# Quantised feed-forward, causal rotary attention, projection and second feed-forward block

A Trainium2 kernel in raw Bass, and a series of changes to it. Each change is traced through the code, then its result is given.

The kernel unpacks three four-bit weights, then applies a half-weighted gated feed-forward layer, causal attention over 16 quads of heads, an output projection and a second feed-forward layer to 2048 tokens of 512 channels. Weights and normalised activations are split into F32R high and low parts, and a product is accumulated in PSUM from three products of those parts. In each phase the engines run separate programs inside an `nc.Block`, and semaphores raised when instructions complete order them over small rings of SBUF and PSUM buffers. In attention the tensor engine interleaves each `unit` of raw scores for the next quad, whose row maxima the vector engine reduces and the sync engine writes into `qs`, with the `scores` and `values` of the current quad, between which the scalar engine takes the exponentials.

## The inputs

The reference program's inputs, by name, type and shape:

~~~text
L0_attn_x: float32 [2, 1024, 512]
L0_attn_wq: float32 [512, 512]
L0_attn_wk: float32 [512, 512]
L0_attn_wv: float32 [512, 512]
L0_attn_wo: float32 [512, 512]
L0_ffn_w1: int32 [5504, 64]
L0_ffn_s1: float32 [11008]
L0_ffn_w2: int32 [5504, 64]
L0_ffn_s2: float32 [11008]
L0_ffn_w3: int32 [5504, 64]
L0_ffn_s3: float32 [11008]
~~~

## The kernel

This version passes the check below. Parts that the changes do not touch are left out, as marked.

~~~python
from contextlib import ExitStack
import numpy as np
import concourse.bass as bass
from concourse import mybir
F32 = mybir.dt.float32
F32R = mybir.dt.float32r
BF16 = mybir.dt.bfloat16
I32 = mybir.dt.int32
ALU = mybir.AluOpType
ACT = mybir.ActivationFunctionType
AX = mybir.AxisListType
P = 128
B, T, C = 2, 1024, 512
TOK = B * T
H, D = 32, 16
HID = 1376
GROUP = 64
KC = C // P
HT = -(-HID // P)
HLAST = HID - (HT - 1) * P
TILES = TOK // P
CHUNK = 512
CT = CHUNK // P
NCH = TOK // CHUNK
EPS = 1e-5
SCALE = D ** -0.5
NEG = -1e30
QUADS = B * H // 4
QT = T // P
ONES = D + 1
HALF = T // 2
def hidden_rows(ht):
    return P if ht < HT - 1 else HLAST
def wait_alone(eng, sem, value, sure, least):
    value = eng.to_reg(value)
    eng.wait_ge(sure, least)
    eng.wait_ge(sem, value)
def parts_of_product(high_a, low_a, high_b, low_b):
    return ((high_a, high_b), (high_a, low_b), (low_a, high_b))
def weights_phase(nc, d, k):
# ... lines 41 to 45 left out
    RPP = 4 * HT
    R2 = HID * C // (2 * GROUP) // P
    BANKS = 6
    with ExitStack() as ctx:
        sb = lambda n, s, t: ctx.enter_context(nc.sbuf_tensor(n, s, t))
        sem = lambda n: ctx.enter_context(nc.semaphore(n))
        packed = [sb(f"packed{i}", [P, RPP, GROUP], I32) for i in range(2)]
        scales = [sb(f"scales{i}", [P, RPP, 2], F32) for i in range(3)]
        deq = [sb(f"deq{i}", [P, RPP, 2, GROUP], F32) for i in range(2)]
        XR = 2
        xs = [sb(f"xs{i}", [P, C], F32) for i in range(XR)]
        whole = [sb(f"whole{i}", [P, 4, P], F32) for i in range(2)]
        turned = [ctx.enter_context(nc.psum_tensor(f"wt{i}", [P, 4, P], F32)) for i in range(BANKS)]
        packed_in = [sem(f"w_packed_in{i}") for i in range(3)]
        unpacked = sem("w_unpacked")
# ... lines 61 to 65 left out
        cleared = sem("w_cleared")
        turned_ok = sem("w_turned")
        high_ok = sem("w_high")
        whole_ok = sem("w_whole")
        low_ok = sem("w_low")
        odd_low_ok = sem("w_odd_low")
        ident_ok = sem("w_ident")
        ident_z = sem("w_ident_zero")
        table_ok = sem("w_table_ok")
        x_in = [sem(f"w_x_in{i}") for i in range(XR)]
        x_seen = sem("w_x_seen")
        var_ok = sem("w_var")
        std_ok = sem("w_std")
        rope_in = sem("w_rope_in")
        def scaled_groups(w, s):
            rows = RPP if w < 2 else R2
            out = deq[w % 2][:, 0:rows, s, :]
            return out.bitcast(I32), scales[w][:, 0:rows, s:s + 1].broadcast_to([P, rows, GROUP]), out
        def source(w, g):
            flat = deq[w % 2][:, :, :, :].rearrange("p r s c -> p (r s c)")
            if w < 2:
                n = hidden_rows(g)
                return [flat[0:n, g * C + c * P:g * C + (c + 1) * P] for c in range(KC)], P, n
            n = hidden_rows(g)
            return [flat[:, b * HID + g * P:b * HID + g * P + n] for b in range(4)], n, P
        def target(w, g, part):
            if w < 2:
                return part[:, :, g * P:g * P + hidden_rows(g)]
            return part[0:hidden_rows(g), g, :].rearrange("h (p b) -> h b p", b=4)
        def bank(w, g):
            _, rows, cols = source(w, g)
            return turned[(w * HT + g) % BANKS][0:rows, :, 0:cols]
        def banks(w, odd):
            return [(w * HT + g, w, g) for g in range(HT) if (w * HT + g) % 2 == odd]
        def whole_of(n, w, g):
            _, rows, cols = source(w, g)
            return whole[n // 2 % 2][0:rows, :, 0:cols]
        with nc.Block() as block:
            @block.sync
            def _(sp):
                def load_x(first, end):
                    for t in range(first, end):
                        if t >= XR:
                            sp.wait_ge(x_seen, t - XR + 1)
                        sp.dma_start(xs[t % XR][:, :], d["x"][t * P:(t + 1) * P, :]).then_inc(x_in[t % XR], 16)
                for w, (name, _, _) in enumerate(packs):
                    src, sc = d[name], d["s" + name[1]]
                    if w >= 2:
# ... lines 114 to 131 left out
                                     src.rearrange("(p r) c -> p (r c)", p=P)).then_inc(packed_in[w], 16)
                        sp.dma_start(scales[w][:, 0:R2, :].rearrange("p r s -> p (r s)"),
                                     sc.rearrange("(p g) -> p g", p=P)).then_inc(packed_in[w], 16)
                load_x(0, TILES)
            @block.gpsimd
            def _(pool):
                for w in range(2):
                    pool.memset(packed[w][:, 4 * (HT - 1):RPP, :], 0).then_inc(cleared, 1)
                    pool.memset(scales[w][:, 4 * (HT - 1):RPP, :], 0.0).then_inc(cleared, 1)
                pool.memset(k.ident[:, :], 0.0).then_inc(ident_z, 1)
                pool.memset(k.table_in[:, :], 1.0).then_inc(table_ok, 1)
                pool.wait_ge(ident_z, 1)
                pool.affine_select(out=k.ident[:, :], in_=k.ident[:, :], compare_op=ALU.not_equal, fill=1.0,
                                   base=0, pattern=[[-1, P]], channel_multiplier=1).then_inc(ident_ok, 1)
                pool.dma_start(k.rope[:, :, :], d["rope"]).then_inc(rope_in, 16)
                def scale(w):
                    pool.wait_ge(odd_float_ok, w + 1)
                    _, by, out = scaled_groups(w, 1)
                    nc.gpsimd.tensor_tensor(out, out, by, ALU.mult).then_inc(odd_ok, 1)
                def low_parts(w):
                    for n, w, g in banks(w, 1):
                        pool.wait_ge(whole_ok, n // 2 + 1)
                        nc.gpsimd.tensor_tensor(target(w, g, packs[w][2]), whole_of(n, w, g),
                                                target(w, g, packs[w][1]).bitcast(F32),
                                                ALU.subtract).then_inc(odd_low_ok, 1)
                scale(0)
                scale(1)
                low_parts(0)
                scale(2)
                low_parts(1)
                low_parts(2)
                pool.wait_ge(rope_in, 16)
            @block.vector
            def _(dve):
                steps = [0]
                def unpack(w):
                    src, bits = packed[w % 2][:, :, :], deq[w % 2][:, :, :, :].bitcast(I32)
                    high_bits, low_bits = bits[:, :, 0, :], bits[:, :, 1, :]
                    even_bits, by, out = scaled_groups(w, 0)
                    dve.wait_ge(packed_in[w], 64 if w < 2 else 32)
                    if w >= 2:
                        dve.wait_ge(turned_ok, (w - 1) * HT)
                    nc.vector.tensor_scalar(low_bits, src, 28, 28, ALU.logical_shift_left, ALU.arith_shift_right
                                            ).then_inc(odd_bits_ok, 1)
                    nc.vector.tensor_scalar(high_bits, src, 4, None, ALU.arith_shift_right).then_inc(unpacked, 1)
# ... lines 177 to 179 left out
                def see():
                    t = seen[0]
                    if t < TILES:
                        dve.wait_ge(x_in[t % XR], 16 * (t // XR + 1))
                        nc.vector.bn_stats(k.stats[:, t, :], xs[t % XR][:, :]).then_inc(x_seen, 1)
                        seen[0] += 1
                def low_parts(w):
                    for n, w, g in banks(w, 0):
                        for _ in range(2):
                            see()
                        dve.wait_ge(high_ok, n + 1)
                        nc.vector.tensor_tensor(target(w, g, packs[w][2]), bank(w, g),
                                                target(w, g, packs[w][1]).bitcast(F32),
                                                ALU.subtract).then_inc(low_ok, 1)
                unpack(0)
                unpack(1)
                low_parts(0)
                unpack(2)
                low_parts(1)
                dve.wait_ge(x_seen, TILES)
                layernorm_factors(nc, dve, k, step, var_ok, std_ok)
                low_parts(2)
            @block.scalar
            def _(act):
                act.wait_ge(table_ok, 1)
                load_function_table(nc, k, ACT.Sqrt)
                def to_float(w):
                    act.wait_ge(odd_bits_ok, w + 1)
                    bits, _, out = scaled_groups(w, 1)
                    nc.scalar.activation(out, bits, ACT.Copy).then_inc(odd_float_ok, 1)
                def high_parts(w):
                    for g in range(HT):
                        act.wait_ge(turned_ok, w * HT + g + 1)
                        n = w * HT + g
                        nc.scalar.activation(target(w, g, packs[w][1]), bank(w, g), ACT.Copy).then_inc(high_ok, 1)
                        if n % 2 == 1:
                            if n // 2 >= 2:
                                act.wait_ge(odd_low_ok, n // 2 - 1)
                            nc.scalar.activation(whole_of(n, w, g), bank(w, g), ACT.Copy).then_inc(whole_ok, 1)
                to_float(0)
                to_float(1)
                high_parts(0)
                to_float(2)
                high_parts(1)
                act.wait_ge(var_ok, 1)
                nc.scalar.activation(k.std[:, :], k.var[:, :], ACT.Sqrt).then_inc(std_ok, 1)
                high_parts(2)
            @block.tensor
            def _(pe):
                pe.wait_ge(ident_ok, 1)
                for w in range(3):
                    pe.wait_ge(even_ok, w + 1)
                    pe.wait_ge(odd_ok, w + 1)
                    for g in range(HT):
                        n = w * HT + g
                        if n >= BANKS:
                            pe.wait_ge(whole_ok if n % 2 else low_ok, (n - BANKS) // 2 + 1)
                        blocks, rows, cols = source(w, g)
                        for b, blk in enumerate(blocks):
                            at = turned[n % BANKS][0:rows, b, 0:cols]
                            last = nc.tensor.transpose(at, blk, k.ident[0:blk.shape[0], 0:blk.shape[0]])
                        last.then_inc(turned_ok, 1)
def load_function_table(nc, k, function):
    nc.scalar.activation(k.table_out[:, :], k.table_in[:, :], function)
# ... lines 244 to 253 left out
def ffn_phase(nc, k, src, dst, tag, stats):
    with ExitStack() as ctx:
        sb = lambda n, s, t: ctx.enter_context(nc.sbuf_tensor(tag + n, s, t))
        ps = lambda n, s: ctx.enter_context(nc.psum_tensor(tag + n, s, F32))
        sem = lambda n: ctx.enter_context(nc.semaphore(tag + n))
# ... lines 259 to 286 left out
        w2_moved = sem("w2_moved")
        def rows(n):
            return src[bass.ds((n & (TILES - 1)) * P, P), :] if not isinstance(n, int) else src[n * P:(n + 1) * P, :]
        with nc.Block() as block:
            @block.sync
            def _(sp):
                for t in range(2):
                    sp.dma_start(xr[t][:, :], rows(t)).then_inc(x_in[t], 16)
                for t in range(2):
                    sp.dma_start(res[t][:, :], rows(t + 2)).then_inc(r_in[t], 16)
                for t in range(2):
                    sp.wait_ge(xn_ok, t + 3)
                    sp.dma_start(res[t][:, :], rows(t)).then_inc(r_in[t], 16)
                def load_next(c, t):
                    wait_alone(sp, xt_ok, c * CT + CT + t - 1, x_in[0], 16)
                    sp.dma_start(xr[t % 2][:, :], rows(c * CT + CT + t)).then_inc(x_in[t % 2], 16)
                def store(c, t):
                    wait_alone(sp, stat_ok, c * CT + t + 1, x_in[0], 16)
                    sp.dma_start(dst[bass.ds((c * CT + t) * P, P), :], res[t % 2][:, :]).then_inc(stored[t % 2], 16)
                def load_residual(c, t):
                    wait_alone(sp, stored[t % 2], c * 32 + (t // 2 + 1) * 16, x_in[0], 16)
                    sp.dma_start(res[t % 2][:, :], rows(c * CT + t + 2)).then_inc(r_in[t % 2], 16)
                with sp.Fori(0, NCH) as c:
                    load_next(c, 0)
                    load_next(c, 1)
                    load_next(c, 2)
                    store(c, 0)
                    load_residual(c, 0)
                    load_next(c, 3)
                    for t in range(1, CT):
                        store(c, t)
                        load_residual(c, t)
                for i in range(2):
                    sp.wait_ge(stored[i], 16 * TILES // 2)
                    sp.wait_ge(r_in[i], 16 * (TILES // 2 + 2))
                    sp.wait_ge(x_in[i], 16 * (TILES + 2) // 2)
            @block.vector
            def _(dve):
                def normalise(n, t, k_in, source=xr, arrived=x_in):
                    dve.wait_ge(arrived[t % 2], k_in)
                    at = (n & (TILES - 1)) if not isinstance(n, int) else n
                    nc.vector.tensor_scalar(xr[t % 2][:, :], source[t % 2][:, :], k.mean[:, bass.ds(at, 1)],
                                            k.rstd[:, bass.ds(at, 1)], ALU.subtract, ALU.mult).then_inc(xn_ok, 1)
                def low_part(n, t):
                    dve.wait_ge(xh_ok, n + 1)
                    at = slice(t * P, (t + 1) * P)
                    nc.vector.tensor_tensor(xnl[:, :, at], pt[t % 2][:, :, :], xnh[:, :, at].bitcast(F32),
                                            ALU.subtract).then_inc(xl_ok, 1)
                for t in range(2):
                    normalise(t, t, 16)
                for t in range(CT):
                    low_part(t, t)
                    if t < 2:
                        normalise(t + 2, t, 16, res, r_in)
                with dve.Fori(0, NCH) as c:
                    for ht in range(HT):
                        n = hidden_rows(ht)
# ... lines 344 to 347 left out
                                                ALU.mult).then_inc(g_ok, 1)
                        if ht in (4, 6):
                            t = (ht - 4) // 2
                            normalise(c * CT + CT + t, t, c * 32 + 32)
                    for t in range(CT):
                        low_part(c * CT + CT + t, t)
                        if t < 2:
                            normalise(c * CT + CT + t + 2, t, c * 32 + 48)
                        dve.wait_ge(y_ok, c * CT + t + 1)
                        dve.wait_ge(r_in[t % 2], c * 32 + (t // 2 + 2) * 16)
                        nc.vector.scalar_tensor_tensor(out=res[t % 2][:, :], in0=py[t % 2][:, :], scalar=0.5,
                                                       in1=res[t % 2][:, :], op0=ALU.mult,
                                                       op1=ALU.add).then_inc(out_ok, 1)
                        dve.wait_ge(out_ok, c * CT + t + 1)
                        if stats:
                            nc.vector.bn_stats(k.stats[:, bass.ds(c * CT + t, 1), :].rearrange("p a s -> p (a s)"),
                                               res[t % 2][:, :]).then_inc(stat_ok, 1)
                        else:
                            dve.sem_inc(stat_ok, 1)
# ... lines 367 to 370 left out
            def _(act):
                def high_part(n, t):
                    act.wait_ge(xt_ok, n + 1)
                    if isinstance(n, int) and n >= 2:
                        act.wait_ge(xl_ok, n - 1)
                    nc.scalar.activation(xnh[:, :, t * P:(t + 1) * P], pt[t % 2][:, :, :], ACT.Copy).then_inc(xh_ok, 1)
                load_function_table(nc, k, ACT.Silu)
                for t in range(CT):
                    high_part(t, t)
                with act.Fori(0, NCH) as c:
                    for ht in range(HT):
                        n = hidden_rows(ht)
                        act.wait_ge(ab_ok, c * HT + ht + 1)
                        if ht >= 2:
                            act.wait_ge(g_ok, c * HT + ht - 1)
                        nc.scalar.activation(sa[ht % 2][0:n, :], pa[ht % 2][0:n, :], ACT.Silu).then_inc(sa_ok, 1)
                        act.wait_ge(g_ok, c * HT + ht + 1)
                        nc.scalar.activation(gh[0:n, ht, :], g32[ht % 2][0:n, :], ACT.Copy).then_inc(gh_ok, 1)
                    for t in range(CT):
                        high_part(c * CT + CT + t, t)
                if stats:
                    act.wait_ge(var_ok, 1)
                    nc.scalar.activation(k.std[:, :], k.var[:, :], ACT.Sqrt).then_inc(std_ok, 1)
            @block.gpsimd
            def _(pool):
                pool.wait_ge(xl_ok, CT)
                for part, far in zip((k.w2h, k.w2l), k.w2_parts):
                    for r, t in ((P, slice(0, HT - 1)), (HLAST, slice(HT - 1, HT))):
                        near, far_ = part[0:r, t, :].bitcast(F32), far[0:r, t, :]
                        to, from_ = (far_, near) if stats else (near, far_)
                        pool.dma_start(to, from_).then_inc(w2_moved, 16)
                with pool.Fori(0, NCH) as c:
                    for ht in range(HT):
                        n = hidden_rows(ht)
                        pool.wait_ge(gh_ok, c * HT + ht + 1)
                        nc.gpsimd.tensor_tensor(gl[0:n, ht, :], g32[ht % 2][0:n, :], gh[0:n, ht, :].bitcast(F32),
                                                ALU.subtract).then_inc(gl_ok, 1)
                pool.wait_ge(w2_moved, 64)
            @block.tensor
            def _(pe):
                def turn(n, t):
                    pe.wait_ge(xn_ok, n + 1)
                    if not isinstance(n, int) or n >= 2:
                        pe.wait_ge(xl_ok, n - 1)
                    for c4 in range(KC):
                        last = nc.tensor.transpose(pt[t % 2][:, c4, :], xr[t % 2][:, c4 * P:(c4 + 1) * P],
                                                   k.ident[:, :])
                    last.then_inc(xt_ok, 1)
                def product(out, wh, wl, ht):
                    n = hidden_rows(ht)
# ... lines 421 to 427 left out
                with pe.Fori(0, NCH) as c:
                    pe.wait_ge(xl_ok, c * CT + CT)
                    for ht in range(HT):
                        n = hidden_rows(ht)
# ... lines 432 to 450 left out
class WeightTurner:
    def __init__(self, nc, k, ctx, sources, parts, banks):
        sem = lambda n: ctx.enter_context(nc.semaphore("tq_" + n))
        self.nc, self.k, self.sources, self.parts, self.banks = nc, k, sources, parts, banks
        self.nat = [ctx.enter_context(nc.sbuf_tensor(f"tq_nat{i}", [P, KC, C], F32)) for i in range(2)]
# ... lines 456 to 474 left out
    def high_parts(self, act, w):
        for n in range(w * KC, (w + 1) * KC):
            act.wait_ge(self.turned, n + 1)
            self.nc.scalar.activation(self.parts[w][0][:, n % KC, :], self.banks[n % 4], ACT.Copy).then_inc(self.high, 1)
    def low_parts(self, dve, w):
        for n in range(w * KC, (w + 1) * KC):
            dve.wait_ge(self.high, n + 1)
            self.nc.vector.tensor_tensor(self.parts[w][1][:, n % KC, :], self.banks[n % 4],
                                         self.parts[w][0][:, n % KC, :].bitcast(F32),
                                         ALU.subtract).then_inc(self.low, 1)
def qkv_phase(nc, d, k, src):
    with ExitStack() as ctx:
        sb = lambda n, s, t: ctx.enter_context(nc.sbuf_tensor(n, s, t))
        ps = lambda n, s: ctx.enter_context(nc.psum_tensor(n, s, F32))
        sem = lambda n: ctx.enter_context(nc.semaphore("q_" + n))
# ... lines 490 to 517 left out
        def rows(n):
            return src[bass.ds((n & (TILES - 1)) * P, P), :] if not isinstance(n, int) else src[n * P:(n + 1) * P, :]
        with nc.Block() as block:
# ... lines 521 to 552 left out
            def _(pool):
                pool.memset(va[:, :, :], 1.0).then_inc(ones_ok, 1)
            @block.vector
            def _(dve):
                def normalise(n, s, count):
                    dve.wait_ge(x_in[s], count)
                    at = (n & (TILES - 1)) if not isinstance(n, int) else n
                    nc.vector.tensor_scalar(xr[s][:, :], xr[s][:, :], k.mean[:, bass.ds(at, 1)],
                                            k.rstd[:, bass.ds(at, 1)], ALU.subtract, ALU.mult).then_inc(xn_ok, 1)
# ... lines 562 to 606 left out
            def _(act):
# ... lines 608 to 618 left out
                def tile(n, s, first=False):
# ... lines 620 to 625 left out
                    nc.scalar.activation(va[:, :, 0:D], pj[2][:, :].rearrange("p (h c) -> p h c", c=D),
                                         ACT.Copy).then_inc(v_ok, 1)
                    for m in range(2):
                        act.wait_ge(rt_ok[m], n + 1)
                        if not first:
                            act.wait_ge(th_out[m], 16 * n)
                        nc.scalar.activation(th[m][:, :, :], pr[m][:, :, :], ACT.Copy).then_inc(th_ok[m], 1)
                for w in range(3):
                    weights.high_parts(act, w)
# ... lines 635 to 643 left out
            def _(pe):
                def turn_x(n, s):
                    pe.wait_ge(xn_ok, n + 1)
                    for c4 in range(KC):
                        last = nc.tensor.transpose(pt[:, c4, :], xr[s][:, c4 * P:(c4 + 1) * P], k.ident[:, :])
                    last.then_inc(xt_ok, 1)
                def project(m, s):
                    pairs = [(x[:, c4, :], w[:, c4, :]) for c4 in range(KC)
# ... lines 652 to 654 left out
                    last.then_inc(pj_ok[m], 1)
                def tile(n, s, first=False):
                    pe.wait_ge(xl_ok, n + 1)
                    if not first:
# ... lines 659 to 685 left out
HQ = QT // 2
PARTS = 4
MROW = P - 2
# ... lines 689 to 701 left out
def attention_phase(nc, k):
    UNITS, STEPS = score_units(), attention_steps()
    NU, NS = len(UNITS), len(STEPS)
    A_UNITS = 1 + sum(1 for u in UNITS if len(u) > 1 and u[0] < HQ)
    BATCH = 1
    AHEAD = 1
    RING = 2
    FIXED = 1000
    assert RING >= AHEAD + BATCH and NS % RING == 0 and HQ % BATCH == 0
    LOADS = 2 * PARTS
    with ExitStack() as ctx:
        sb = lambda n, s, t: ctx.enter_context(nc.sbuf_tensor("a_" + n, s, t))
        ps = lambda n, s: ctx.enter_context(nc.psum_tensor("a_" + n, s, F32))
        sem = lambda n: ctx.enter_context(nc.semaphore("a_" + n))
# ... lines 716 to 744 left out
        sums = sb("sums", [2 * H, HALF], F32)
        sums_in, inverted, inv_out = sem("sums_in"), sem("inverted"), sem("inv_out")
        osb_ok = sem("osb_ok")
        def quads(eng):
            with eng.Fori(0, QUADS // 2 - 1) as it:
                yield 2 * it, 0
                yield 2 * it + 1, 1
            yield QUADS - 2, 0
            yield QUADS - 1, 1
        def more(q, ahead):
            return not isinstance(q, int) or q + ahead < QUADS
        def loaded(q, s, dmas):
# ... lines 757 to 760 left out
            return flat[:, 0:2 * step].rearrange("p (x w) -> p x w", w=step)[:, :, 0:width]
        weights = [(half + 1) * HALF - q0 + FIXED for half, j, q0 in (STEPS[AHEAD:] + STEPS[:AHEAD]) for _ in range(2)]
        issued = [0] + [round(NU * sum(weights[1:i + 1]) / sum(weights[1:])) for i in range(1, 2 * NS)]
        with nc.Block() as block:
            @block.sync
            def _(sp):
                def load(q, s, half):
# ... lines 768 to 773 left out
                def put_max(q, s, half):
                    sp.wait_ge(mx_ok, (q + half) * NU + UNITS.index((half,)) + 1)
                    for x, m in enumerate((mh[half], ml[half])):
                        sp.dma_start(qs[s][MROW + x:MROW + x + 1, half, :, :].rearrange("o h t -> o (h t)").bitcast(F32),
# ... lines 778 to 785 left out
                for q, s in quads(sp):
                    if not more(q, 2) and s == 0:
                        for half in range(2):
                            sp.wait_ge(o_out[half], 16 * (QUADS // 2 + 1))
                        move_sums(sp, k, sums, 0, True, sums_in)
                    put_max(q, s, 1)
                    if more(q, 1):
                        put_max(q + 1, 1 - s, 0)
                    if more(q, 2):
                        wait_alone(sp, pv_ok, q * NS + 2 * HQ, qk_in[0][0], 16)
                        load(q + 2, s, 0)
                        wait_alone(sp, pv_ok, q * NS + NS, qk_in[0][0], 16)
                        load(q + 2, s, 1)
                sp.wait_ge(inverted, 1)
                move_sums(sp, k, sums, 0, False, inv_out)
                sp.wait_ge(inv_out, 32)
                for i in range(2):
                    sp.wait_ge(m_in[i], 32 * QUADS)
            @block.gpsimd
            def _(pool):
# ... lines 806 to 821 left out
                pool.wait_ge(const_ok, 3)
                nc.gpsimd.memset(qs[1][PARTS * D:P, :, :, :].bitcast(F32), 0.0).then_inc(clear2_ok, 1)
                nc.gpsimd.memset(ks[1][PARTS * D:P, :, :, :].bitcast(F32), 1.0).then_inc(clear2_ok, 1)
                pool.wait_ge(osb_ok, 2)
                for half in range(2):
# ... lines 827 to 834 left out
                for i in range(2):
                    pool.wait_ge(o_out[i], 16 * (QUADS + 1))
            @block.vector
            def _(dve):
                def unit(u, q):
                    if len(UNITS[u]) == 1:
                        return split(u, q, UNITS[u][0])
                    i, half, heads, width = UNITS[u]
                    dve.wait_ge(sc_ok, q * NU + u + 1)
                    nh = len(heads)
                    to = mx[0][:, 0:4 * HQ] if i < HQ else by_half[half][:, :]
                    to = to.rearrange("p (h i) -> p h i", h=4)[:, heads[0]:heads[0] + nh, i % HQ]
                    nc.vector.tensor_reduce(to, psc[u % 3][:, 0:nh * width].rearrange("p (h w) -> p h w", h=nh),
                                            AX.X, ALU.max).then_inc(mx_ok, 1)
                    if u == NU - 1:
                        dve.wait_ge(mx_ok, q * NU + u + 1)
                        nc.vector.tensor_tensor(mx[1][:, 0:4 * HQ], by_half[0][:, :], by_half[1][:, :],
                                                ALU.max).then_inc(mxb_ok, 1)
# ... lines 853 to 881 left out
            def _(act):
                def exps(n, q):
                    half, j, q0 = STEPS[n]
                    width = (half + 1) * HALF - q0
                    for pair in range(2):
                        act.wait_ge(st_ok, q * (2 * NS) + 2 * n + pair + 1)
                        nc.scalar.activation(pr[n % RING][:, 2 * pair:2 * pair + 2, 0:width],
                                             two_heads(pair, width), ACT.Exp, scale=SCALE).then_inc(ex_ok, 1)
                def output(half, q):
                    act.wait_ge(pv_ok, q * NS + (HQ if half == 0 else NS))
                    act.wait_ge(o_out[half], q * 16 + 16)
                    nc.scalar.activation(osb[half][:, :], po[:, :], ACT.Copy).then_inc(o_ok, 1)
                for n in range(AHEAD):
                    exps(n, 0)
                for q, s in quads(act):
                    for n in range(AHEAD, NS):
                        exps(n, q)
                        if n == HQ + AHEAD - 1:
                            output(0, q)
                    if more(q, 1):
                        for n in range(AHEAD):
                            exps(n, q + 1)
                    output(1, q)
            @block.tensor
            def _(pe):
                def add_mask(tiles, m):
                    return nc.tensor.matmul(tiles, identb[:, :], m[:, :].unsqueeze(1).broadcast_to(tiles.shape),
                                            start=False, stop=True)
                def unit(u, q, s):
                    before = u - 3 if u >= 3 else max(v for v in range(NU) if v % 3 == u) - NU
                    if before >= 0 or not isinstance(q, int) or q > 0:
                        pe.wait_ge(mx_ok, q * NU + before + 1)
                    if len(UNITS[u]) == 1:
                        if UNITS[u][0] == 1 and (not isinstance(q, int) or q > 0):
                            pe.wait_ge(mxb_ok, q)
                        nc.tensor.transpose(psc[u % 3][:, 0:P], mx[UNITS[u][0]][:, :], k.ident[:, :]
                                            ).then_inc(sc_ok, 1)
                        return
                    i, half, heads, width = UNITS[u]
                    if u == 1:
                        pe.wait_ge(qk_in[s][0], loaded(q, s, LOADS))
                    if u == A_UNITS:
                        pe.wait_ge(qk_in[s][1], loaded(q, s, LOADS))
                    diagonal = (i + 1) * P == half * HALF + width
                    out = psc[u % 3][:, 0:len(heads) * width].rearrange("p (h w) -> p h w", w=width)
                    for x, h in enumerate(heads):
                        last = nc.tensor.matmul(out[:, x, :], qs[s][0:MROW, i // HQ, h, bass.ts(i % HQ, P)],
                                                ks[s][0:MROW, half, h, 0:width],
                                                start=x == 0, stop=h == heads[-1] and not diagonal)
                    if diagonal:
                        last = add_mask(out[:, :, width - P:width], mask)
                    last.then_inc(sc_ok, 1)
                def scores(n, q, s, pair):
                    half, j, q0 = STEPS[n]
                    width = (half + 1) * HALF - q0
                    if j == 0 and pair == 0:
                        pe.wait_ge(m_in[half], q * 32 + 32)
                    if n > 0 or not isinstance(q, int) or q > 0:
                        pe.wait_ge(ex_ok, q * (2 * NS) + 2 * n - 1 + pair)
                    out, diagonal = two_heads(pair, width), q0 == j * P
                    shared = 2 * width <= HALF
                    for x in range(2):
                        h = 2 * pair + x
                        last = nc.tensor.matmul(out[:, x, :], ks[s][0:P, j // HQ, h, bass.ts(j % HQ, P)],
                                                qs[s][0:P, half, h, HALF - width:HALF],
                                                start=x == 0 or not shared,
                                                stop=not diagonal and (x == 1 or not shared))
                    if diagonal:
                        for x in ([slice(0, 2)] if shared else [slice(0, 1), slice(1, 2)]):
                            last = add_mask(out[:, x, 0:P], mask_t)
                    last.then_inc(st_ok, 1)
                def values(n, q, s):
                    half, j, q0 = STEPS[n]
                    width = (half + 1) * HALF - q0
                    pe.wait_ge(ex_ok, q * (2 * NS) + 2 * n + 2)
                    if n == 0:
                        pe.wait_ge(v_in[s], loaded(q, s, 1))
# ... lines 959 to 963 left out
                                                start=j == 0, stop=j == HQ * (half + 1) - 1,
                                                tile_position=(0, 32 * h))
                    last.then_inc(pv_ok, 1)
                def quad(q, s):
                    done = 0
                    for n0 in range(0, NS, BATCH):
                        for x in range(2 * BATCH):
                            n, pair = n0 + AHEAD + x // 2, x % 2
                            if n < NS:
                                scores(n, q, s, pair)
                            elif more(q, 1):
                                scores(n - NS, q + 1, 1 - s, pair)
                            upto = issued[2 * n0 + x]
                            for u in range(done, upto):
                                if more(q, 1) or u == 0:
                                    unit(u, q + 1, 1 - s)
                            done = upto
                        for n in range(n0, n0 + BATCH):
                            values(n, q, s)
                pe.wait_ge(const_ok, 3)
                pe.wait_ge(mstep, 2)
                pe.wait_ge(clear_ok, 2)
                for u in range(NU):
                    if u == A_UNITS:
                        pe.wait_ge(clear_ok, 4)
                    unit(u, 0, 0)
                for n in range(AHEAD):
                    for pair in range(2):
                        scores(n, 0, 0, pair)
                pe.wait_ge(clear2_ok, 2)
                for q, s in quads(pe):
                    quad(q, s)
def move_sums(sp, k, sums, b, load, done):
    rows = slice(b * (H // 4), (b + 1) * (H // 4))
    for x in range(2):
        at = slice(x * HALF, (x + 1) * HALF)
        on_chip = sums[x * H:(x + 1) * H, :]
        if load:
            o4 = k.o.rearrange("(q h r) t -> q h r t", h=4, r=32)
            sp.dma_start(on_chip, o4[rows, :, D, at].rearrange("q h t -> (q h) t")).then_inc(done, 16)
        else:
            sp.dma_start(k.inverse[rows, :, at].rearrange("q h t -> (q h) t"), on_chip).then_inc(done, 16)
def project_phase(nc, d, k, src, dst):
    with ExitStack() as ctx:
        sb = lambda n, s, t: ctx.enter_context(nc.sbuf_tensor("o_" + n, s, t))
        ps = lambda n, s: ctx.enter_context(nc.psum_tensor("o_" + n, s, F32))
        sem = lambda n: ctx.enter_context(nc.semaphore("o_" + n))
        W = 2 * P
        NB = TOK // W
        L = 2 * W
        NL = T // L
# ... lines 1015 to 1019 left out
        R = 4
# ... lines 1021 to 1030 left out
        with nc.Block() as block:
            @block.sync
            def _(sp):
                for n in range(B * NL):
                    b, at = n // NL, slice(n % NL * L, (n % NL + 1) * L)
                    s = n % 2
                    if n == NL:
                        sp.wait_ge(inverted, 1)
                        move_sums(sp, k, sums, 1, False, inv_out)
                        sp.wait_ge(inv_out, 32)
                    if n >= 2:
                        sp.wait_ge(ol_ok, 2 * (n - 1))
                    for g in range(KC):
                        q = b * (H // 4) + 2 * g
                        sp.dma_start(on[s][:, g, :], o4[q:q + 2, :, 0:D, at].rearrange("q h r t -> (q h) r t")
                                     ).then_inc(o_in[s], 16)
                        sp.dma_start(sm[s][:, g, :], k.inverse[q:q + 2, :, at].rearrange("q h t -> (q h) t")
                                     .unsqueeze(1).broadcast_to([8, D, L])).then_inc(o_in[s], 16)
                    if n == 0:
                        move_sums(sp, k, sums, 1, True, sums_in)
            @block.gpsimd
            def _(pool):
                for n in range(NB):
                    if n % 2 == 0:
                        pool.wait_ge(o_in[n // 2 % 2], 16 * 2 * KC * (n // 4 + 1))
                    s, at = n // 2 % 2, slice(n % 2 * W, (n % 2 + 1) * W)
                    nc.gpsimd.tensor_tensor(on[s][:, :, at], on[s][:, :, at], sm[s][:, :, at], ALU.mult).then_inc(norm_ok, 1)
            @block.vector
            def _(dve):
                def low_part(n):
                    dve.wait_ge(oh_ok, n + 1)
                    nc.vector.tensor_tensor(ol[n % 2][:, :, :], on[n // 2 % 2][:, :, n % 2 * W:(n % 2 + 1) * W],
                                            oh[n % 2][:, :, :].bitcast(F32), ALU.subtract).then_inc(ol_ok, 1)
                low_part(0)
                dve.wait_ge(sums_in, 32)
                nc.vector.reciprocal(sums[:, :], sums[:, :]).then_inc(inverted, 1)
                low_part(1)
                for n in range(NB):
                    for t in range(2):
                        m = 2 * n + t
                        dve.wait_ge(y_ok, m + 1)
                        dve.wait_ge(r_in[m // R], 16)
                        nc.vector.tensor_tensor(res[:, m, :], res[:, m, :], py[m % 4][:, :],
                                                ALU.add).then_inc(out_ok, 1)
                        if t == 1 and n + 2 < NB:
                            low_part(n + 2)
                        dve.wait_ge(out_ok, m + 1)
                        nc.vector.bn_stats(k.stats[:, m, :], res[:, m, :]).then_inc(stat_ok, 1)
                        if m > 0:
                            dve.wait_ge(stat_ok, m)
                            nc.vector.bn_aggr(k.moments[:, m - 1, :], k.stats[:, m - 1, :])
                dve.wait_ge(stat_ok, TILES)
                layernorm_factors(nc, dve, k, step, var_ok, std_ok, [TILES - 1])
# ... lines 1084 to 1086 left out
                def rows(x, m, n):
                    return x[m * P:(m + n) * P, :].rearrange("(t p) c -> p t c", p=P)
                def load_residual(i):
                    act.dma_start(res[:, R * i:R * (i + 1), :], rows(src, R * i, R)).then_inc(r_in[i], 16)
# ... lines 1091 to 1111 left out
            def _(pe):
                for m in range(TILES):
                    s, t = m // 2 % 2, m % 2
                    pe.wait_ge(ol_ok, m // 2 + 1)
                    if m >= 4:
                        pe.wait_ge(out_ok, m - 3)
                    pairs = [(x[:, g, t * P:(t + 1) * P], w[:, g, :]) for g in range(KC)
                             for x, w in parts_of_product(oh[s], ol[s], k.woh, k.wol)]
                    for i, (x, w) in enumerate(pairs):
                        last = nc.tensor.matmul(py[m % 4][:, :], x, w, start=i == 0, stop=i == len(pairs) - 1)
                    last.then_inc(y_ok, 1)
class Kept:
    pass
def build(nc, d, out):
    k = Kept()
    scratch = lambda n, s: nc.dram_tensor(n, s, F32).ap()
# ... lines 1128 to 1134 left out
    with ExitStack() as ctx:
        sb = lambda n, s, t: ctx.enter_context(nc.sbuf_tensor(n, s, t))
# ... lines 1137 to 1145 left out
        with ExitStack() as w2:
            k.w2h, k.w2l = [w2.enter_context(nc.sbuf_tensor(n, [P, HT, C], F32R)) for n in ("w2h", "w2l")]
            weights_phase(nc, d, k)
            ffn_phase(nc, k, d["x"], k.x1, "f1_", True)
        with ExitStack() as wo:
            k.woh, k.wol = [wo.enter_context(nc.sbuf_tensor(n, [P, KC, C], F32R)) for n in ("woh", "wol")]
# ... lines 1152 to 1154 left out
        with ExitStack() as w2:
            k.w2h, k.w2l = [w2.enter_context(nc.sbuf_tensor(n, [P, HT, C], F32R)) for n in ("w2h_again", "w2l_again")]
            ffn_phase(nc, k, k.x2, out, "f2_", False)
NAMES = {"x": "L0_attn_x", "wq": "L0_attn_wq", "wk": "L0_attn_wk", "wv": "L0_attn_wv", "wo": "L0_attn_wo",
# ... lines 1159 to 1163 left out
def kernel(**inputs):
# ... lines 1165 to 1172 left out
    d = {n[3:]: nc.dram_tensor(n, a.shape, _mybir.dt.from_np(a.dtype), kind="ExternalInput").ap()
         for n, a in arrays.items()}
    out = nc.dram_tensor("out", (TOK, C), F32, kind="ExternalOutput").ap()
# ... lines 1176 to 1179 left out
~~~

## The check

Each version is built for the chip and then run in the instruction-level simulator with its race detector on. The run must end, and the outputs must be finite and agree with the reference within bounds. A version can fail by a data race (a PSUM bank conflict among them), a semaphore race, a deadlock, NaN or inf, wrong values, a read of memory that it has not written, or a refusal by the build. The simulator fills memory that was never written with NaN and refuses most reads of bytes that still belong to an earlier tile.

## Change 1, to the kernel above

~~~diff
--- before.py
+++ after.py
@@ -52,9 +52,7 @@
         packed = [sb(f"packed{i}", [P, RPP, GROUP], I32) for i in range(2)]
         scales = [sb(f"scales{i}", [P, RPP, 2], F32) for i in range(3)]
         deq = [sb(f"deq{i}", [P, RPP, 2, GROUP], F32) for i in range(2)]
-        XR = 2
-        xs = [sb(f"xs{i}", [P, C], F32) for i in range(XR)]
-        whole = [sb(f"whole{i}", [P, 4, P], F32) for i in range(2)]
+        xs = [sb(f"xs{i}", [P, C], F32) for i in range(2)]
         turned = [ctx.enter_context(nc.psum_tensor(f"wt{i}", [P, 4, P], F32)) for i in range(BANKS)]
         packed_in = [sem(f"w_packed_in{i}") for i in range(3)]
         unpacked = sem("w_unpacked")
@@ -66,13 +64,11 @@
         cleared = sem("w_cleared")
         turned_ok = sem("w_turned")
         high_ok = sem("w_high")
-        whole_ok = sem("w_whole")
         low_ok = sem("w_low")
-        odd_low_ok = sem("w_odd_low")
         ident_ok = sem("w_ident")
         ident_z = sem("w_ident_zero")
         table_ok = sem("w_table_ok")
-        x_in = [sem(f"w_x_in{i}") for i in range(XR)]
+        x_in = [sem(f"w_x_in{i}") for i in range(2)]
         x_seen = sem("w_x_seen")
         var_ok = sem("w_var")
         std_ok = sem("w_std")
@@ -95,19 +91,9 @@
         def bank(w, g):
             _, rows, cols = source(w, g)
             return turned[(w * HT + g) % BANKS][0:rows, :, 0:cols]
-        def banks(w, odd):
-            return [(w * HT + g, w, g) for g in range(HT) if (w * HT + g) % 2 == odd]
-        def whole_of(n, w, g):
-            _, rows, cols = source(w, g)
-            return whole[n // 2 % 2][0:rows, :, 0:cols]
         with nc.Block() as block:
             @block.sync
             def _(sp):
-                def load_x(first, end):
-                    for t in range(first, end):
-                        if t >= XR:
-                            sp.wait_ge(x_seen, t - XR + 1)
-                        sp.dma_start(xs[t % XR][:, :], d["x"][t * P:(t + 1) * P, :]).then_inc(x_in[t % XR], 16)
                 for w, (name, _, _) in enumerate(packs):
                     src, sc = d[name], d["s" + name[1]]
                     if w >= 2:
@@ -132,7 +118,10 @@
                                      src.rearrange("(p r) c -> p (r c)", p=P)).then_inc(packed_in[w], 16)
                         sp.dma_start(scales[w][:, 0:R2, :].rearrange("p r s -> p (r s)"),
                                      sc.rearrange("(p g) -> p g", p=P)).then_inc(packed_in[w], 16)
-                load_x(0, TILES)
+                for t in range(TILES):
+                    if t >= 2:
+                        sp.wait_ge(x_seen, t - 1)
+                    sp.dma_start(xs[t % 2][:, :], d["x"][t * P:(t + 1) * P, :]).then_inc(x_in[t % 2], 16)
             @block.gpsimd
             def _(pool):
                 for w in range(2):
@@ -144,22 +133,10 @@
                 pool.affine_select(out=k.ident[:, :], in_=k.ident[:, :], compare_op=ALU.not_equal, fill=1.0,
                                    base=0, pattern=[[-1, P]], channel_multiplier=1).then_inc(ident_ok, 1)
                 pool.dma_start(k.rope[:, :, :], d["rope"]).then_inc(rope_in, 16)
-                def scale(w):
+                for w in range(3):
                     pool.wait_ge(odd_float_ok, w + 1)
                     _, by, out = scaled_groups(w, 1)
                     nc.gpsimd.tensor_tensor(out, out, by, ALU.mult).then_inc(odd_ok, 1)
-                def low_parts(w):
-                    for n, w, g in banks(w, 1):
-                        pool.wait_ge(whole_ok, n // 2 + 1)
-                        nc.gpsimd.tensor_tensor(target(w, g, packs[w][2]), whole_of(n, w, g),
-                                                target(w, g, packs[w][1]).bitcast(F32),
-                                                ALU.subtract).then_inc(odd_low_ok, 1)
-                scale(0)
-                scale(1)
-                low_parts(0)
-                scale(2)
-                low_parts(1)
-                low_parts(2)
                 pool.wait_ge(rope_in, 16)
             @block.vector
             def _(dve):
@@ -170,7 +147,7 @@
                     even_bits, by, out = scaled_groups(w, 0)
                     dve.wait_ge(packed_in[w], 64 if w < 2 else 32)
                     if w >= 2:
-                        dve.wait_ge(turned_ok, (w - 1) * HT)
+                        dve.wait_ge(low_ok, (w - 1) * HT)
                     nc.vector.tensor_scalar(low_bits, src, 28, 28, ALU.logical_shift_left, ALU.arith_shift_right
                                             ).then_inc(odd_bits_ok, 1)
                     nc.vector.tensor_scalar(high_bits, src, 4, None, ALU.arith_shift_right).then_inc(unpacked, 1)
@@ -180,14 +157,13 @@
                 def see():
                     t = seen[0]
                     if t < TILES:
-                        dve.wait_ge(x_in[t % XR], 16 * (t // XR + 1))
-                        nc.vector.bn_stats(k.stats[:, t, :], xs[t % XR][:, :]).then_inc(x_seen, 1)
+                        dve.wait_ge(x_in[t % 2], 16 * (t // 2 + 1))
+                        nc.vector.bn_stats(k.stats[:, t, :], xs[t % 2][:, :]).then_inc(x_seen, 1)
                         seen[0] += 1
                 def low_parts(w):
-                    for n, w, g in banks(w, 0):
-                        for _ in range(2):
-                            see()
-                        dve.wait_ge(high_ok, n + 1)
+                    for g in range(HT):
+                        see()
+                        dve.wait_ge(high_ok, w * HT + g + 1)
                         nc.vector.tensor_tensor(target(w, g, packs[w][2]), bank(w, g),
                                                 target(w, g, packs[w][1]).bitcast(F32),
                                                 ALU.subtract).then_inc(low_ok, 1)
@@ -210,12 +186,7 @@
                 def high_parts(w):
                     for g in range(HT):
                         act.wait_ge(turned_ok, w * HT + g + 1)
-                        n = w * HT + g
                         nc.scalar.activation(target(w, g, packs[w][1]), bank(w, g), ACT.Copy).then_inc(high_ok, 1)
-                        if n % 2 == 1:
-                            if n // 2 >= 2:
-                                act.wait_ge(odd_low_ok, n // 2 - 1)
-                            nc.scalar.activation(whole_of(n, w, g), bank(w, g), ACT.Copy).then_inc(whole_ok, 1)
                 to_float(0)
                 to_float(1)
                 high_parts(0)
@@ -233,7 +204,7 @@
                     for g in range(HT):
                         n = w * HT + g
                         if n >= BANKS:
-                            pe.wait_ge(whole_ok if n % 2 else low_ok, (n - BANKS) // 2 + 1)
+                            pe.wait_ge(low_ok, n - BANKS + 1)
                         blocks, rows, cols = source(w, g)
                         for b, blk in enumerate(blocks):
                             at = turned[n % BANKS][0:rows, b, 0:cols]
~~~

This change drops the `whole` buffers with `whole_ok` and `odd_low_ok`, and gives every low part to the vector engine. Two things are to be checked: whether the tensor engine's `low_ok` wait guarantees that both readers of a `turned` bank have finished before it is overwritten, and whether one `see()` per group still brings `x_seen` to `TILES` before `layernorm_factors`.

The tensor engine waits for `low_ok` to reach `n - BANKS + 1`, which is `n - 5`, before it writes the bank that group `n - 6` used. Only the vector engine raises `low_ok`, once per group in order, when its `tensor_tensor` on that bank completes. That instruction starts after `high_ok` reaches `w * HT + g + 1`, which the scalar engine's `activation` on the same bank raises on completion. So the count means that both reads are over. The same chain keeps two engines from reading one bank at once, which the PSUM page of the Trainium skill calls a collision.

`HT` is 11 and `TILES` is 16. `low_parts(0)` sees tiles 0 to 10, and `low_parts(1)` sees tiles 11 to 15 in its first five groups, both before `dve.wait_ge(x_seen, TILES)`. Between them `unpack(2)` asks `low_ok` for 11, the number of increments already issued. Once the weights' loads are issued, a reload of `xs[t % 2]` waits only for tile `t - 2` to be seen, so loads keep pace and `x_seen` reaches 16.

Verdict: it passes the check.

Result: the version passed the check.

## Change 2, on top of change 1

~~~diff
--- before.py
+++ after.py
@@ -172,9 +172,9 @@
                 low_parts(0)
                 unpack(2)
                 low_parts(1)
+                low_parts(2)
                 dve.wait_ge(x_seen, TILES)
                 layernorm_factors(nc, dve, k, step, var_ok, std_ok)
-                low_parts(2)
             @block.scalar
             def _(act):
                 act.wait_ge(table_ok, 1)
@@ -192,9 +192,9 @@
                 high_parts(0)
                 to_float(2)
                 high_parts(1)
+                high_parts(2)
                 act.wait_ge(var_ok, 1)
                 nc.scalar.activation(k.std[:, :], k.var[:, :], ACT.Sqrt).then_inc(std_ok, 1)
-                high_parts(2)
             @block.tensor
             def _(pe):
                 pe.wait_ge(ident_ok, 1)
@@ -263,10 +263,10 @@
             def _(sp):
                 for t in range(2):
                     sp.dma_start(xr[t][:, :], rows(t)).then_inc(x_in[t], 16)
+                for t in range(2, CT):
+                    sp.wait_ge(xt_ok, t - 1)
+                    sp.dma_start(xr[t % 2][:, :], rows(t)).then_inc(x_in[t % 2], 16)
                 for t in range(2):
-                    sp.dma_start(res[t][:, :], rows(t + 2)).then_inc(r_in[t], 16)
-                for t in range(2):
-                    sp.wait_ge(xn_ok, t + 3)
                     sp.dma_start(res[t][:, :], rows(t)).then_inc(r_in[t], 16)
                 def load_next(c, t):
                     wait_alone(sp, xt_ok, c * CT + CT + t - 1, x_in[0], 16)
@@ -289,14 +289,14 @@
                         load_residual(c, t)
                 for i in range(2):
                     sp.wait_ge(stored[i], 16 * TILES // 2)
-                    sp.wait_ge(r_in[i], 16 * (TILES // 2 + 2))
-                    sp.wait_ge(x_in[i], 16 * (TILES + 2) // 2)
+                    sp.wait_ge(r_in[i], 16 * (TILES // 2 + 1))
+                    sp.wait_ge(x_in[i], 16 * (TILES + CT) // 2)
             @block.vector
             def _(dve):
-                def normalise(n, t, k_in, source=xr, arrived=x_in):
-                    dve.wait_ge(arrived[t % 2], k_in)
+                def normalise(n, t, k_in):
+                    dve.wait_ge(x_in[t % 2], k_in)
                     at = (n & (TILES - 1)) if not isinstance(n, int) else n
-                    nc.vector.tensor_scalar(xr[t % 2][:, :], source[t % 2][:, :], k.mean[:, bass.ds(at, 1)],
+                    nc.vector.tensor_scalar(xr[t % 2][:, :], xr[t % 2][:, :], k.mean[:, bass.ds(at, 1)],
                                             k.rstd[:, bass.ds(at, 1)], ALU.subtract, ALU.mult).then_inc(xn_ok, 1)
                 def low_part(n, t):
                     dve.wait_ge(xh_ok, n + 1)
@@ -308,7 +308,7 @@
                 for t in range(CT):
                     low_part(t, t)
                     if t < 2:
-                        normalise(t + 2, t, 16, res, r_in)
+                        normalise(t + 2, t, 32)
                 with dve.Fori(0, NCH) as c:
                     for ht in range(HT):
                         n = hidden_rows(ht)
@@ -319,13 +319,13 @@
                                                 ALU.mult).then_inc(g_ok, 1)
                         if ht in (4, 6):
                             t = (ht - 4) // 2
-                            normalise(c * CT + CT + t, t, c * 32 + 32)
+                            normalise(c * CT + CT + t, t, c * 32 + 48)
                     for t in range(CT):
                         low_part(c * CT + CT + t, t)
                         if t < 2:
-                            normalise(c * CT + CT + t + 2, t, c * 32 + 48)
+                            normalise(c * CT + CT + t + 2, t, c * 32 + 64)
                         dve.wait_ge(y_ok, c * CT + t + 1)
-                        dve.wait_ge(r_in[t % 2], c * 32 + (t // 2 + 2) * 16)
+                        dve.wait_ge(r_in[t % 2], c * 32 + (t // 2 + 1) * 16)
                         nc.vector.scalar_tensor_tensor(out=res[t % 2][:, :], in0=py[t % 2][:, :], scalar=0.5,
                                                        in1=res[t % 2][:, :], op0=ALU.mult,
                                                        op1=ALU.add).then_inc(out_ok, 1)
@@ -677,7 +677,7 @@
     BATCH = 1
     AHEAD = 1
     RING = 2
-    FIXED = 1000
+    FIXED = 4000
     assert RING >= AHEAD + BATCH and NS % RING == 0 and HQ % BATCH == 0
     LOADS = 2 * PARTS
     with ExitStack() as ctx:
~~~

This change moves the third weight's parts ahead of `layernorm_factors`, loads all early `ffn_phase` tiles through `xr`, and raises `FIXED`. Two things are to be checked: whether each `x_in` and `r_in` threshold matches the loads that `sync` has issued by then, and whether the new `issued` places each split unit before the `scores` call whose `m_in` wait depends on it.

`sync` loads tiles 0 and 1, bringing each `x_in` to 16, then tiles 2 and 3 once `xt_ok` shows tiles 0 and 1 transposed, bringing each to 32, as `normalise(t + 2, t, 32)` asks. Each trip adds two loads per buffer, reaching `c * 32 + 48` and `c * 32 + 64`; four trips end at 160, which is `16 * (TILES + CT) // 2`. `r_in` starts at 16 and gains 32 a trip: trip 0 asks for 16 and 32, and the end is 144. All thresholds match. No group in `weights_phase` waits for `var_ok` or `std_ok`, so moving the third weight's parts forward adds no cycle.

`put_max(q, s, 1)` needs unit 0 of the next pass, before `scores(HQ, q)` in slot 6. Widths are at most 512, so slots 1 to 5 hold at least 5·4000/(23·4512) of the weight, 19 percent; eight query tiles and two splits make at least ten units, so `issued[5]` is at least 2.

The half-0 split must precede slot 22. Slots 22 and 23 weigh `STEPS[0]`, whose width of 512 no step exceeds, so a larger `FIXED` shrinks their share. `issued[21]` is not below that of the version it starts from.

Verdict: it passes the check.

Result: the version passed the check.

## Change 3, on top of change 1

~~~diff
--- before.py
+++ after.py
@@ -172,9 +172,9 @@
                 low_parts(0)
                 unpack(2)
                 low_parts(1)
+                low_parts(2)
                 dve.wait_ge(x_seen, TILES)
                 layernorm_factors(nc, dve, k, step, var_ok, std_ok)
-                low_parts(2)
             @block.scalar
             def _(act):
                 act.wait_ge(table_ok, 1)
@@ -192,9 +192,9 @@
                 high_parts(0)
                 to_float(2)
                 high_parts(1)
+                high_parts(2)
                 act.wait_ge(var_ok, 1)
                 nc.scalar.activation(k.std[:, :], k.var[:, :], ACT.Sqrt).then_inc(std_ok, 1)
-                high_parts(2)
             @block.tensor
             def _(pe):
                 pe.wait_ge(ident_ok, 1)
@@ -677,7 +677,7 @@
     BATCH = 1
     AHEAD = 1
     RING = 2
-    FIXED = 1000
+    FIXED = 4000
     assert RING >= AHEAD + BATCH and NS % RING == 0 and HQ % BATCH == 0
     LOADS = 2 * PARTS
     with ExitStack() as ctx:
~~~

This change runs `high_parts(2)` and `low_parts(2)` before the layernorm factors and their square root, and raises `FIXED` to 4000. Two things are to be checked: whether the vector and scalar orders leave no cycle among `high_ok`, `low_ok`, `var_ok` and `std_ok`, and whether the new `issued` places each split unit before the `scores` call whose `m_in` wait depends on it.

Group `n` has three links: its high part waits for `turned_ok` at `n + 1`, its low part for `high_ok` at `n + 1`, and, from group 6 on, the tensor engine's group `n` for `low_ok` at `n - 5`. `unpack(2)` asks `low_ok` for 11, after `low_parts(0)` has issued 11, and `to_float(2)` follows `high_parts(0)`. None of the 33 groups waits for `var_ok` or `std_ok`. Both engines finish all groups before `layernorm_factors` on one side and `act.wait_ge(var_ok, 1)` on the other, so no cycle forms. `x_seen` has its 16 within the first 22 groups.

`put_max(q, s, 1)` waits for unit 0 of the next pass, which must precede slot 6, where `scores(HQ, q)` stands. Weights lie between 4000 and 4512, so slots 1 to 5 hold over 19 percent of the weight of slots 1 to 23; with at least ten units, `issued[5]` is 2 or more.

The half-0 split must precede slot 22. The last two slots weigh `STEPS[0]`, which no step exceeds in width; raising `FIXED` lowers their share, so `issued[21]` does not fall from the version it starts from.

Verdict: it passes the check.

Result: the version passed the check.
